# A change to a kernel

A Trainium2 kernel in raw Bass. Each change is traced through the code before it is run; then its result is given, and at the end why.

## The inputs

The reference program's inputs, by name, type and shape:

~~~text
x: float32 [8, 512, 512]
ctx_2048: float32 [8, 512, 1024]
mask_BxS2_fk1: float32 [8, 512]
L0_attn_pos: float32 [1023, 1, 512]
L0_attn_in_proj_weight: float32 [1536, 512]
L0_attn_in_proj_bias: float32 [1536]
L0_attn_pos_proj_weight: float32 [512, 512]
L0_attn_pos_proj_bias: float32 [512]
L0_attn_out_proj_weight: float32 [512, 512]
L0_attn_out_proj_bias: float32 [512]
L0_attn_r_w_bias: float32 [16, 32]
L0_attn_r_r_bias: float32 [16, 32]
L0_xattn_W_src: float32 [1024, 1024]
L0_xattn_b_src: float32 [1024]
L0_xattn_W_tgt: float32 [512, 512]
L0_xattn_b_tgt: float32 [512]
L0_xattn_W_out: float32 [512, 1024]
L0_xattn_b_out: float32 [512]
L0_ffn_w1: float32 [2048, 512]
L0_ffn_b1: float32 [2048]
L0_ffn_w2: float32 [512, 2048]
L0_ffn_b2: float32 [512]
~~~

## The kernel

This version passes the check below. Parts that the changes do not touch are left out, as marked.

~~~python
from contextlib import ExitStack
import concourse.bass as bass
from concourse import mybir
F32 = mybir.dt.float32
F16 = mybir.dt.float16
F8 = mybir.dt.float8e4
ALU = mybir.AluOpType
ACT = mybir.ActivationFunctionType
AX = mybir.AxisListType
P = 128
E = 512
KT = E // P
T = 8
B = 512
NB = B // P
# ... lines 16 to 19 left out
NBATCH = 8
H2, D2 = 8, 64
DV = D2 + 1
FF = 2048
FT = FF // P
WS = 64.0
# ... lines 26 to 31 left out
class Sems:
    def __init__(self, nc, ctx):
        self.nc, self.ctx = nc, ctx
    def __call__(self, name):
        return self.ctx.enter_context(self.nc.semaphore(name))
# ... lines 37 to 42 stand in the diff
    pool.tensor_tensor(vs[:, :], mv[:, 1:2], w.consts[:, 1:2], ALU.add).then_inc(done, 1)
    pool.wait_ge(done, at + 1)
    pool.tensor_tensor(out[:, 0:1], vs[:, :], w.consts[:, 0:1], ALU.pow).then_inc(done, 1)
# ... lines 46 to 49 left out
def identity(nc, pool, ident, made):
    pool.memset(ident[:, :], 0.0).then_inc(made, 1)
    pool.wait_ge(made, 1)
    pool.affine_select(out=ident[:, :], in_=ident[:, :], compare_op=ALU.not_equal, fill=1.0, base=0,
                       pattern=[[-1, P]], channel_multiplier=1).then_inc(made, 1)
def scale_rows(act, raw, step):
    act.activation(raw, raw, ACT.Copy, scale=WS).then_inc(step, 1)
def negated_high_rows(dve, rows, raw, step):
    dve.tensor_scalar(rows, raw, -1.0, None, ALU.mult).then_inc(step, 1)
def split_rows(dve, rows, raw, ident, step):
    dve.scalar_tensor_tensor(out=rows, in0=rows, scalar=ident[0:2, 1:2], in1=raw, op0=ALU.mult,
                             op1=ALU.add).then_inc(step, 1)
def prepare_a(nc, ctx, d, w):
    sb = lambda name, shape, dt: ctx.enter_context(nc.sbuf_tensor(name, shape, dt))
    sem = Sems(nc, ctx)
# ... lines 65 to 75 left out
    trb = [ctx.enter_context(nc.psum_tensor(f"pa_tr{i}", [P, 512], F32)) for i in range(4)]
# ... lines 77 to 79 left out
    made, zeroed, scaled = sem("a_made"), sem("a_zeroed"), sem("a_scaled")
    loaded = {n: sem(f"a_ld_{n}") for n in ("win0", "win1", "win2", "wo", "wp", "ws", "small")}
    tr_filled, tr_hi, tr_lo = sem("a_tr_filled"), sem("a_tr_hi"), sem("a_tr_lo")
    pos_filled, pos_ready, pb_ready = sem("a_pos_filled"), sem("a_pos_ready"), sem("a_pb_ready")
    g_filled, g_hi, g_lo, step = sem("a_g_filled"), sem("a_g_hi"), sem("a_g_lo"), sem("a_step")
# ... lines 85 to 92 left out
    with nc.Block() as block:
        @block.sync
        def _(sp):
# ... lines 96 to 102 left out
            for t in range(2):
                sp.dma_start(w.xn[t][:, :], d.x[t, 0:P, :]).then_inc(w.xn_ld[t], 16)
        @block.scalar
        def _(act):
# ... lines 107 to 117 left out
            for n, (name, _, hi, lo) in enumerate(jobs):
                if n == POS_AT:
                    act.wait_ge(pos_filled, 1)
                    act.activation(posT[:, :, :], posb[:, 0:KT * R].rearrange("p (k r) -> p k r", k=KT),
                                   ACT.Copy).then_inc(pos_ready, 1)
                if n == POS_AT + 2:
                    act.wait_ge(step, 3)
                    scale_rows(act, raw[:, 0:BG], scaled)
                if n == G_AT:
                    for i in range(2):
                        act.wait_ge(g_filled, i + 1)
                        act.activation(w.gT[0][:, 2 * i:2 * i + 2, :, :],
                                       gb[i][:, :].rearrange("p (k h r) -> p k h r", k=2, h=H1), ACT.Copy,
                                       scale=WS).then_inc(g_hi, 1)
                act.wait_ge(tr_filled, n + 1)
                src = trb[n % 4][:, :].rearrange("p (k o) -> p k o", k=4)
                act.activation(hi, src, ACT.Copy, scale=1.0 if lo is None else WS).then_inc(tr_hi, 1)
        @block.gpsimd
        def _(pool):
            identity(nc, pool, w.ident, made)
            pool.memset(w.ones[:, :], 1.0).then_inc(made, 1)
# ... lines 139 to 143 left out
        def _(pe):
# ... lines 145 to 168 left out
            pe.wait_ge(made, 2)
            seen = set()
            for n, (name, src, _, lo) in enumerate(jobs):
# ... lines 172 to 180 left out
                for k in range(4):
                    mm = pe.transpose(trb[n % 4][:, k * P:(k + 1) * P], src[:, k * P:(k + 1) * P], w.ident[:, :])
                mm.then_inc(tr_filled, 1)
        @block.vector
        def _(dve):
            def biases_and_projected_positions():
                dve.wait_ge(loaded["small"], 16 * 12)
                dve.wait_ge(zeroed, 2)
                for q in range(2):
                    dve.tensor_tensor(bqr2[:, :, q], bcols[:, 1, :], bcols[:, 2, :], ALU.add).then_inc(step, 1)
                dve.tensor_tensor(raw[:, 0:E], raw[:, 0:E], rww[:, :], ALU.add).then_inc(step, 1)
# ... lines 192 to 197 left out
                dve.wait_ge(step, 3)
                dve.sem_inc(pb_ready, 1)
            def position_weights():
                dve.wait_ge(g_filled, 3)
                dve.tensor_scalar(raw[:, BG:NROW], g0b[0:2, 0:256], WS, None, ALU.mult).then_inc(step, 1)
                for n in range(2):
                    dve.wait_ge(g_hi, n + 1)
                    dve.scalar_tensor_tensor(
                        out=w.gT[1][:, 2 * n:2 * n + 2, :, :].rearrange("p k h r -> p (k h r)"), in0=gb[n][:, :],
                        scalar=WS, in1=w.gT[0][:, 2 * n:2 * n + 2, :, :].rearrange("p k h r -> p (k h r)"),
                        op0=ALU.mult, op1=ALU.subtract).then_inc(g_lo, 1)
                dve.wait_ge(step, 6)
                negated_high_rows(dve, w.rows[:, BG:NROW], raw[:, BG:NROW], step)
                dve.wait_ge(step, 7)
                split_rows(dve, w.rows[:, BG:NROW], raw[:, BG:NROW], w.ident, step)
            for n, (name, _, hi, lo) in enumerate(jobs):
                if n == POS_AT:
                    biases_and_projected_positions()
                if n == POS_AT + 4:
                    dve.wait_ge(scaled, 1)
                    negated_high_rows(dve, w.rows[:, 0:BG], raw[:, 0:BG], step)
                if n == POS_AT + 8:
                    dve.wait_ge(step, 4)
                    split_rows(dve, w.rows[:, 0:BG], raw[:, 0:BG], w.ident, step)
# ... lines 222 to 224 left out
                src = trb[n % 4][:, :].rearrange("p (k o) -> p k o", k=4)
                if lo is None:
                    dve.sem_inc(tr_lo, 1)
                else:
                    dve.scalar_tensor_tensor(out=lo, in0=src, scalar=WS, in1=hi, op0=ALU.mult,
                                             op1=ALU.subtract).then_inc(tr_lo, 1)
def phase_a(nc, ctx, d, w):
    sb = lambda name, shape, dt: ctx.enter_context(nc.sbuf_tensor(name, shape, dt))
    sem = Sems(nc, ctx)
    pair = lambda name, shape: [sb(f"{name}_{x}", shape, F16) for x in ("hi", "lo")]
    q, k = w.q, w.k
    v = sb("v", [P, T, E], F32)
    bd = sb("bd", [P, T, H1, T], F32)
    pr = sb("pr", [P, T, H1, T], F32)
    prod = sb("prod", [P, T, E], F32)
    mx = sb("mx", [P, T, H1], F32)
    xT = pair("xT", [P, T, KT, P])
# ... lines 242 to 254 left out
    bank = lambda name: ctx.enter_context(nc.psum_tensor(name, [P, 512], F32))
    st_b, xt_b, ct_b = bank("st_b"), bank("xt_b"), bank("ct_b")
    pj_b = [bank(f"pj_b{i}") for i in range(2)]
    sm_b = [bank(f"sm_b{i}") for i in range(2)]
    om_b = bank("om_b")
    names = ("st_filled", "st_hi", "st_lo", "xt_filled", "xt_hi", "xt_lo", "ct_filled", "ct_hi", "ct_lo",
             "pj_filled", "pj_copied", "sm_filled", "sm_hi", "sm_lo", "om_filled", "om_used", "sc_prod", "sc_done",
             "av_prod", "av_done", "probs", "exped", "ln_stats", "ln_mv", "ln_rstd", "ln_done",
             "mk_scaled")
# ... lines 264 to 271 stand in the diff
    m_in = d.mask.rearrange("b (hs st p) -> b hs p st", hs=2, p=P)
    x_in = d.x.rearrange("t (nb p) e -> nb t p e", p=P)
    x1_o = w.x1_d.rearrange("t (nb p) e -> nb t p e", p=P)
    QUARTERS = 8 * NBATCH
    def slots(b, phase):
        for t in range(T):
            off = t + (8 if phase == "AV" else 0)
            yield t, 16 * b + off, off
    def has_transposes(b, off):
        return not (isinstance(b, int) and 16 * b + off + 4 >= QUARTERS)
    def bank4(bank):
        return bank[:, :].rearrange("p (j c) -> p j c", j=4)
    def cT_part(z, off):
        return cT[(off // 4) % 2][z][:, 4 * (off % 2):4 * (off % 2) + 4, (off % 4) // 2 * P:((off % 4) // 2 + 1) * P]
    with nc.Block() as block:
        @block.sync
        def _(sp):
            def load_context(b, off):
                wait_from(sp, s["st_filled"], 16 * b + off - 1)
                stand_alone(sp, alone["sp"])
                sp.dma_start(cn[off % 2][:, :], ctx_q[2 * b + off // 8, (off % 8) // 4, (off % 4) // 2, :,
                                                      off % 2, :]).then_inc(cn_ld[off % 2], 16)
            def load_mask(b, off):
# ... lines 295 to 298 left out
                with nc.allow_non_contiguous_dma(reason="a mask as a column"):
                    sp.dma_start(mk[(off // 4) % 2][:, :], m_in[2 * b + off // 8, (off % 8) // 4]).then_inc(
                        mk_ld[(off // 4) % 2], 16)
            def load_x(b, t):
                wait_from(sp, s["xt_filled"], 8 * b + t - 1)
                stand_alone(sp, alone["sp"])
                sp.dma_start(xn[t % 2][:, :], x_in[b, t]).then_inc(xn_ld[t % 2], 16)
            def store_stage(b, off):
# ... lines 307 to 310 left out
                for z in range(2):
                    if c < 2:
                        dst = kt_out[batch, z, :, 2 * c:2 * c + 2, hs * 256:(hs + 1) * 256]
                        src = stage[off % 2][z][:, :].rearrange("p (o s) -> p o s", o=2)
                    else:
                        dst = v_out[batch, z, 2 * hs + c - 2]
                        src = stage[off % 2][z][:, :]
                    sp.dma_start(dst, src).then_inc(st_out[off % 2], 16)
            def load_residual(b, t):
                sp.wait_ge(s["om_used"], 8 * b + max(t, 1))
                stand_alone(sp, alone["sp"])
                sp.dma_start(xres[t % 2][:, :], x_in[b, t]).then_inc(xres_ld[t % 2], 16)
            def store_x1(b, t):
                sp.wait_ge(s["ln_done"], 8 * b + t + 1)
                stand_alone(sp, alone["sp"])
                sp.dma_start(x1_o[b, t], x1[t % 2][:, :]).then_inc(x1_out[t % 2], 16)
            def s_phase(b, tail):
                for t, _, off in slots(b, "S"):
# ... lines 329 to 335 left out
                    if t < T - 1:
                        store_stage(b, off)
            def load_x_next(b, t):
                if not (isinstance(b, int) and b == NB - 1):
                    load_x(b + 1, t)
            def av_phase(b):
                load_x_next(b, 0)
                store_stage(b, T - 1)
                for t, _, off in slots(b, "AV"):
                    if has_transposes(b, off + 1):
                        load_context(b, off + 5)
                    if t < T - 1:
# ... lines 348 to 355 left out
            for i in range(2):
                sp.sem_inc(x1_out[i], 16)
# ... lines 358 to 360 left out
            for t in range(2, T):
# ... lines 362 to 365 left out
            with sp.Fori(0, NB - 1) as b:
                av_phase(b)
                s_phase(b + 1, True)
            if w.b_ld is not None:
                sp.wait_ge(s["sc_done"], 8 * NB)
                sp.dma_start(w.wt_n, d.tgt_w.rearrange("(o p) k -> p o k", p=P)).then_inc(w.b_ld["wt"], 16)
                sp.dma_start(w.wx_n, d.xout_w.rearrange("(o p) k -> p o k", p=P)).then_inc(w.b_ld["wx"], 16)
            av_phase(NB - 1)
# ... lines 374 to 382 stand in the diff
                i = (off // 4) % 2
                wait_from(pool, s["sm_lo"], 16 * b + off - 4)
                pool.wait_ge(mk_ld[i], 16 * (2 * b + off // 8 + 1))
# ... lines 386 to 404 left out
            with pool.Fori(0, NB - 1) as b:
                av_phase(b)
                s_phase(b + 1, True)
            av_phase(NB - 1)
            for t in (6, 7):
                norm_factors(NB - 1, t)
        @block.tensor
        def _(pe):
            def context_transposes(b, off):
                wait_from(pe, s["st_lo"], 16 * b + off)
                pe.wait_ge(cn_ld[off % 2], 16 * (8 * b + off // 2 + 1))
# ... lines 416 to 418 left out
            def x_transposes(b, t):
                wait_from(pe, s["xt_lo"], 8 * b + t)
                pe.wait_ge(xn_ld[t % 2], 16 * (4 * b + t // 2 + 1))
                for j in range(KT):
                    mm = pe.transpose(xt_b[:, j * P:(j + 1) * P], xn[t % 2][:, j * P:(j + 1) * P], w.ident[:, :])
# ... lines 424 to 440 left out
            def queries_keys(b, t):
# ... lines 442 to 445 left out
                rel = slice(T - 1 - t, 2 * T - 1 - t)
# ... lines 447 to 523 left out
        def _(act):
            def context_hi(b, off):
                act.wait_ge(s["st_filled"], 16 * b + off + 1)
                act.activation(cT_part(0, off), bank4(st_b), ACT.Copy).then_inc(s["st_hi"], 1)
            def x_hi(b, t):
                act.wait_ge(s["xt_filled"], 8 * b + t + 1)
                act.activation(xT[0][:, t, :, :], bank4(xt_b), ACT.Copy).then_inc(s["xt_hi"], 1)
            def context1_hi(b, t):
                act.wait_ge(s["ct_filled"], 8 * b + t + 1)
                act.activation(c1T[0][:, :, :], bank4(ct_b), ACT.Copy).then_inc(s["ct_hi"], 1)
            def copy_projection(b, c, t, dst, free):
                wait_from(act, *free)
                act.wait_ge(s["pj_filled"], 32 * b + c + 1)
                src = pj_b[c % 2]
                src = src[:, 0:P].rearrange("p (h r) -> p h r", h=H1) if dst is bd else src[:, :]
                act.activation(dst[:, t], src, ACT.Copy, scale=1.0 / WS).then_inc(s["pj_copied"], 1)
# ... lines 540 to 547 left out
            def stage_hi(b, off):
                n = 16 * b + off
                act.wait_ge(s["sm_filled"], n + 1)
                wait_from(act, st_out[off % 2], 32 * (8 * b + off // 2))
# ... lines 552 to 609 left out
        def _(dve):
            def low(dst, bank, hi, done, count, out):
                dve.wait_ge(done, count)
                dve.tensor_tensor(dst, bank, hi, ALU.subtract).then_inc(out, 1)
# ... lines 614 to 619 left out
            def stage_lo(b, off):
                scale = mks[(off // 4) % 2][:, off % 4 - 2:off % 4 - 1] if off % 4 >= 2 else 1.0 / WS
                hi, lo = stage[off % 2]
# ... lines 623 to 672 left out
            def residual_and_moments(b, t):
                n, i = 8 * b + t, t % 2
                dve.wait_ge(s["om_filled"], n + 1)
                dve.wait_ge(xres_ld[i], 16 * (4 * b + t // 2 + 1))
                dve.wait_ge(x1_out[i], 16 * (4 * b + t // 2 + 1))
# ... lines 678 to 695 left out
            def av_phase(b):
                last = isinstance(b, int) and b == NB - 1
# ... lines 698 to 717 left out
            for t in range(T):
# ... lines 719 to 722 left out
            with dve.Fori(0, NB - 1) as b:
                av_phase(b)
                s_phase(b + 1, True)
            av_phase(NB - 1)
            context1_lo(NB - 1, 7)
            for t in (6, 7):
                residual_and_moments(NB - 1, t)
def phase_b(nc, ctx, d, w):
    sb = lambda name, shape, dt: ctx.enter_context(nc.sbuf_tensor(name, shape, dt))
    sem = Sems(nc, ctx)
    pair = lambda name, shape: [sb(f"{name}_{x}", shape, F16) for x in ("hi", "lo")]
    wtT, wxT, w1T = pair("wtT", [P, KT, E]), pair("wxT", [P, 2 * KT, E]), pair("w1T", [P, KT, FF])
    w2T = sb("w2T", [P, FT, E], F8)
    rows_b = sb("rows_b", [2, E], F16)
    b2q = sb("b2q", [1, E], F16)
    b1, bt = sb("b1", [P, FT], F32), sb("bt", [P, 4], F32)
# ... lines 739 to 744 left out
    q1 = sb("q1", [P, H2, B], F16)
    q2 = sb("q2", [P, H2, B], F16)
    k2 = sb("k2", [P, H2, B], F16)
    k1 = sb("k1", [P, H2, B], F16)
    v_hi, v_lo = sb("v_hi", [P, 4, H2, DV], F16), sb("v_lo", [P, 4, E], F16)
    mz = sb("mz", [P, 8, DV], F16)
# ... lines 751 to 760 left out
    hq = sb("hq", [P, FT, B], F8)
    w1_n = [z[:, 2 * i:2 * i + 2, :].rearrange("p a b -> p (a b)").bitcast(F32) for z in x2T for i in range(2)]
    w2_n = [hq[:, 4 * i:4 * i + 4, :].rearrange("p a b -> p (a b)").bitcast(F32) for i in range(4)]
# ... lines 764 to 769 left out
    bank = lambda name: ctx.enter_context(nc.psum_tensor(name, [P, 512], F32))
    st_b = [bank(f"b_st{i}") for i in range(2)]
    sx_b = [bank(f"b_sx{i}") for i in range(2)]
    ff_b = [bank(f"b_ff{i}") for i in range(2)]
    av_b, mr_b = bank("b_av"), bank("b_mr")
    tq_b, om_b = [*st_b, mr_b, av_b], [*sx_b, *ff_b]
    names = ("xt_filled", "xt_hi", "xt_lo", "q_filled", "q_masked", "q_hi", "q_lo", "m_made", "sx_filled", "sx_max",
             "negm", "mr_filled", "mr_copied", "st_filled", "st_exp", "p_hi", "p_lo", "av_filled", "o_rden",
# ... lines 778 to 784 stand in the diff
    xr_ld = [sem(f"B_xr_ld{i}") for i in range(4)]
    out_st = [sem(f"B_out_st{i}") for i in range(4)]
    w1_ld, w2_ld = ([sem(f"B_{n}_ld{i}") for i in range(4)] for n in ("w1", "w2"))
    alone = {e: sem(f"B_alone_{e}") for e in ("sp", "dve", "pe", "act")}
    x1_in = w.x1_d.rearrange("b (tt p) e -> b p tt e", p=P)
    k_in = w.kT_d.rearrange("b z (h d) s -> b z d h s", h=H2)
# ... lines 791 to 793 left out
    col = lambda z, i: z[:, :, i * P:(i + 1) * P]
    bank4 = lambda z: z[:, :].rearrange("p (j c) -> p j c", j=4)
    jobs = [(w.wt_n[:, o_, :], col(wtT[0], o_), col(wtT[1], o_)) for o_ in range(4)]
# ... lines 797 to 803 stand in the diff
            def load_heads(b, first):
                if not first:
# ... lines 806 to 808 left out
                with nc.allow_non_contiguous_dma(reason="a mask as a column"):
                    sp.dma_start(mcol[:, :], m_col[b]).then_inc(s["m_ld"], 16)
# ... lines 811 to 817 stand in the diff
                    sp.dma_start(v_hi[:, st, :, 0:D2], v_in[b, 0][:, st, :].rearrange("p (h d) -> p h d", h=H2)
                                 ).then_inc(s["v_ld"], 16)
                sp.dma_start(v_lo[:, :, :], v_in[b, 1]).then_inc(s["v_ld"], 16)
            def load_x1(b, first):
                if not first:
# ... lines 823 to 825 left out
            def load_residual(b, tt, first):
                if not first:
# ... lines 828 to 830 left out
            def queries(b, g):
                sp.wait_ge(s["q_lo"], 4 * b + 2 * g + 2)
                stand_alone(sp, alone["sp"])
                for a in range(2):
                    rows, tiles = slice(a * D2, (a + 1) * D2), slice(2 * g, 2 * g + 2)
                    heads = slice(4 * g + a, 4 * g + 4, 2)
                    for dst in (q1[0:D2, heads, :], q1[D2:2 * D2, heads, :]):
                        sp.dma_start(dst, qn[0][rows, tiles, :]).then_inc(qs_ld[g], 16)
                    sp.dma_start(q2[0:D2, heads, :], qn[1][rows, tiles, :]).then_inc(qs_ld[g], 16)
# ... lines 840 to 843 left out
            def load_weights(n):
                if n >= 4:
                    sp.wait_ge(s["w1_filled"], n - 3)
                sp.dma_start(w1_n[n % 4], d.w1[n * P:(n + 1) * P, :]).then_inc(w1_ld[n % 4], 16)
                if n >= 4:
# ... lines 849 to 856 stand in the diff
            for n in range(4):
                load_weights(n)
            load_x1(1, False)
            sp.wait_ge(s["wq_filled"], 4)
            for tt in range(4):
                load_residual(0, tt, True)
            for n in range(4, FT):
                load_weights(n)
            load_heads(1, False)
            with sp.Fori(0, NBATCH - 2) as b:
                for g in range(2):
                    queries(b + 1, g)
# ... lines 869 to 874 left out
            last = NBATCH - 1
            for g in range(2):
                queries(last, g)
# ... lines 878 to 882 left out
                store(last, tt)
            for tt in range(4):
# ... lines 885 to 897 stand in the diff
                    for tt in range(4):
                        pool.wait_ge(s[l + "_mv"], 4 * b + tt + 1)
# ... lines 900 to 902 left out
        def _(pe):
            def transposes(bank, src, done):
                for j in range(4):
                    mm = pe.transpose(bank[:, j * P:(j + 1) * P], src[:, j * P:(j + 1) * P], w.ident[:, :])
                mm.then_inc(done, 1)
            def products(out, operands, bias, done, start=True):
                for n, (a, c) in enumerate(operands):
                    end = bias is None and done is not None and n == len(operands) - 1
                    mm = pe.matmul(out, a, c, start=(start and n == 0), stop=end)
                if bias is not None:
                    mm = pe.matmul(out, bias[0], bias[1], start=False, stop=True)
                if done is not None:
                    mm.then_inc(done, 1)
            def x1_transposes(b, first):
                pe.wait_ge(s["x_ld"], 16 * (b + 1))
                for tt in range(4):
                    if not first:
                        pe.wait_ge(s["ot_lo"], 4 * (b - 1) + tt + 1)
                    transposes(tq_b[tt], x1n[:, tt, :], s["xt_filled"])
            def queries(b, i):
                if i == 0:
                    pe.wait_ge(s["xt_lo"], 4 * b + 4)
                products(tq_b[i][:, :], [t for j in range(KT) for t in terms([col(z, i)[:, j] for z in wtT],
                                                                             [z[:, j, :] for z in x1T])],
                         None, s["q_filled"])
            def scores(b, h, half):
                for tt in (2 * half, 2 * half + 1):
                    if h or tt >= 2:
                        pe.wait_ge(s["sx_max"], 32 * b + 4 * h + tt - 1)
                    pe.matmul(sx_b[tt % 2][:, :], q1[:, h, tt * P:(tt + 1) * P], k1[:, h, :], start=True,
                              stop=True).then_inc(s["sx_filled"], 1)
            def maximum_row(b, h):
                pe.wait_ge(s["negm"], 8 * b + h + 1)
                for tt in range(4):
                    mm = pe.matmul(mr_b[0:DV, tt * P:(tt + 1) * P], mz[:, 4 * (h % 2) + tt, :], ident16[:, :],
                                   start=True, stop=True)
                mm.then_inc(s["mr_filled"], 1)
            def transposed_scores(b, h, half):
                for st in (2 * half, 2 * half + 1):
# ... lines 942 to 947 left out
                    pe.matmul(st_b[st % 2][:, :], k2[:, h, keys], q2[:, h, :], start=False,
                              stop=True).then_inc(s["st_filled"], 1)
            def values(b, h):
# ... lines 951 to 953 left out
                hi, lo = ph
                for tt in range(4):
                    dst = av_b[:, tt * DV:(tt + 1) * DV]
                    rows = slice(tt * P, (tt + 1) * P)
                    for st in range(4):
                        pe.matmul(dst, hi[:, st, rows], v_hi[:, st, h, :], start=(st == 0), stop=False)
                        pe.matmul(dst[:, 0:D2], hi[:, st, rows], v_lo[:, st, h * D2:(h + 1) * D2], start=False,
                                  stop=False)
# ... lines 962 to 971 stand in the diff
                    return weight_transposes(f)
                if f == 0:
                    pe.wait_ge(s["x2t_lo"], 4 * b + 4)
                if f >= 2:
                    pe.wait_ge(s["relu"], 16 * b + f - 1)
                products(ff_b[f % 2][:, :], [t for j in range(KT) for t in terms([col(z, f)[:, j] for z in w1T],
                                                                                 [z[:, j, :] for z in x2T])],
                         None, s["f1_filled"])
            def feed_forward2(b, tt):
                if b is None:
                    return
                if tt == 0:
                    pe.wait_ge(s["relu"], 16 * b + 16)
# ... lines 985 to 987 left out
                    stand_alone(pe, alone["pe"])
                products(ff_b[tt % 2][:, :], [(col(hq, tt)[:, f], w2T[:, f, :]) for f in range(FT)],
# ... lines 990 to 1000 stand in the diff
                    if h + 1 == H2 // 2:
                        pe.wait_ge(qs_ld[1], 96 * (b + 1))
                    if h + 1 < H2:
                        scores(b, h + 1, 0)
                    transposed_scores(b, h, 0)
                    if h == 1:
                        pe.wait_ge(s["v_ld"], 80 * (b + 1))
                    if h:
# ... lines 1009 to 1021 stand in the diff
                feed_forward2(ff, 2)
                feed_forward2(ff, 3)
                pe.wait_ge(s["o_norm"], 8 * b + 8)
                for tt in range(4):
                    transposes(tq_b[tt], o[:, tt, :], s["ot_filled"])
                for tt in range(4):
                    if tt >= 2:
# ... lines 1029 to 1035 stand in the diff
            def output_rest(b):
                pe.wait_ge(s["ot_lo"], 4 * b + 4)
                for tt in range(4):
# ... lines 1039 to 1044 stand in the diff
                    transposes(om_b[tt], x2[:, tt, :], s["x2t_filled"])
            for n, (src, _, _) in enumerate(jobs):
                if n in (0, 4):
                    pe.wait_ge(w.b_ld["wx" if n else "wt"], 16)
                if n >= 4:
                    pe.wait_ge(s["wq_lo"], n - 3)
# ... lines 1051 to 1068 stand in the diff
            x2_transposes(last)
            for f in range(FT):
                feed_forward1(last, f)
# ... lines 1072 to 1074 left out
        def _(act):
            def hi(dst, src, filled, count, done, scale=1.0):
                act.wait_ge(filled, count)
                act.activation(dst, src, ACT.Copy, scale=scale).then_inc(done, 1)
            def maximum_row(b, h):
                act.wait_ge(s["mr_filled"], 8 * b + h + 1)
                act.activation(q2[D2:DV, h, :], mr_b[D2:DV, :], ACT.Copy).then_inc(s["mr_copied"], 1)
            def normalize(l, b, tt):
                act.wait_ge(s[l + "_rstd"], 4 * (4 * b + tt) + 4)
                f = rstd[tt + (4 if l == "l3" else 0)]
# ... lines 1085 to 1093 stand in the diff
                act.wait_ge(s["f1_filled"], 16 * b + f + 1)
                stand_alone(act, alone["act"])
                act.activation(hq[:, f, :], ff_b[f % 2][:, :], ACT.Relu, bias=b1[:, f:f + 1], scale=1.0 / WS,
                               saturate=False).then_inc(s["relu"], 1)
            def exponentials(b, h, half):
                for st in (2 * half, 2 * half + 1):
# ... lines 1100 to 1102 left out
                    act.activation(pf[:, st, :], st_b[st % 2][:, :], ACT.Exp, bias=mbias[:, st:st + 1],
                                   scale=D2 ** -0.5).then_inc(s["st_exp"], 1)
            def exponentials_high(b, h, half):
# ... lines 1106 to 1108 left out
                hi(ph[0][:, part, :], pf[:, part, :], s["st_exp"], 32 * b + 4 * h + 2 * half + 2, s["p_hi"])
            def x1_hi(b):
                for tt in range(4):
                    hi(col(x1T[0], tt), bank4(tq_b[tt]), s["xt_filled"], 4 * b + tt + 1, s["xt_hi"])
            def queries_hi(b, i):
# ... lines 1114 to 1132 stand in the diff
                for tt in range(4):
                    hi(col(oT[0], tt), bank4(tq_b[tt]), s["ot_filled"], 4 * b + tt + 1, s["ot_hi"])
                if ff is not None:
                    normalize("l3", ff, 2)
                    normalize("l3", ff, 3)
            def x2_hi(b):
                for tt in range(4):
                    hi(col(x2T[0], tt), bank4(om_b[tt]), s["x2t_filled"], 4 * b + tt + 1, s["x2t_hi"])
            for z in range(2):
                act.dma_start(raw[z:z + 1, :], d.xout_b.rearrange("(a n) -> a n", a=1)).then_inc(s["rows_ld"], 16)
            act.dma_start(b2_n[:, :], d.b2.rearrange("(a n) -> a n", a=1)).then_inc(s["rows_ld"], 16)
            with nc.allow_non_contiguous_dma(reason="a bias as a column"):
                act.dma_start(b1[:, :], d.b1.rearrange("(o p) -> p o", p=P)).then_inc(s["cols_ld"], 16)
                act.dma_start(bt[:, :], d.tgt_b.rearrange("(o p) -> p o", p=P)).then_inc(s["cols_ld"], 16)
            for n, (_, high, _) in enumerate(jobs):
                hi(high, bank4(om_b[n % 4]), s["wq_filled"], n + 1, s["wq_hi"], WS)
            x1_hi(0)
# ... lines 1150 to 1156 stand in the diff
                for tt in range(3):
                    normalize("l2", b, tt)
# ... lines 1159 to 1166 stand in the diff
            for tt in range(4):
                normalize("l2", last, tt)
            x2_hi(last)
            for f in range(FT):
                relu(last, f)
# ... lines 1172 to 1174 left out
        def _(dve):
            def low(dst, bank, hi, done, count, out):
                dve.wait_ge(done, count)
                dve.tensor_tensor(dst, bank, hi, ALU.subtract).then_inc(out, 1)
            def weights_low(dst, bank, hi, done, count, out):
                dve.wait_ge(done, count)
                dve.scalar_tensor_tensor(out=dst, in0=bank4(bank), scalar=WS, in1=hi, op0=ALU.mult,
# ... lines 1182 to 1188 stand in the diff
                stand_alone(dve, alone["dve"])
                dve.bn_aggr(mv[i][:, :], stats[i % 4][:, :]).then_inc(s[l + "_mv"], 1)
            def masks(b):
# ... lines 1192 to 1196 left out
                dve.tensor_scalar(mrow[:, :], mrow[:, :], 1.0 / WS, None, ALU.mult).then_inc(s["m_made"], 1)
            def queries_masked(b, i):
                if i == 0:
                    dve.wait_ge(s["m_made"], 3 * b + 3)
                dve.wait_ge(s["q_filled"], 4 * b + i + 1)
                if i >= 2:
                    dve.wait_ge(s["q_lo"], 4 * b + i - 1)
                dve.scalar_tensor_tensor(out=qf[i % 2][:, :], in0=tq_b[i][:, :], scalar=bt[:, i:i + 1],
                                         in1=mrow[:, :], op0=ALU.add, op1=ALU.mult).then_inc(s["q_masked"], 1)
            def queries_low(b, i):
                low(qn[1][:, i, :], qf[i % 2][:, :], qn[0][:, i, :], s["q_hi"], 4 * b + i + 1, s["q_lo"])
            def maximum(b, h, half):
                for tt in (2 * half, 2 * half + 1):
                    dve.wait_ge(s["sx_filled"], 32 * b + 4 * h + tt + 1)
                    if h or tt:
                        dve.wait_ge(s["sx_max"], 32 * b + 4 * h + tt)
                    stand_alone(dve, alone["dve"])
                    dve.tensor_tensor_reduce(junk[:, :], sx_b[tt % 2][:, :], mneg[:, :], 1.0, NEG, ALU.add, ALU.max,
                                             mx[:, h % 2, tt:tt + 1]).then_inc(s["sx_max"], 1)
                if half:
                    dve.wait_ge(s["sx_max"], 32 * b + 4 * h + 4)
                    dve.tensor_scalar(mz[:, 4 * (h % 2):4 * (h % 2) + 4, D2], mx[:, h % 2, :], -1.0, None,
                                      ALU.mult).then_inc(s["negm"], 1)
# ... lines 1220 to 1223 left out
            def normalized(b, h):
                av = av_b[:, 0:4 * DV].rearrange("p (t c) -> p t c", t=4)
                dve.wait_ge(s["av_filled"], 8 * b + h + 1)
                dve.reciprocal(rden[:, h % 2, :], av[:, :, D2]).then_inc(s["o_rden"], 1)
                dve.wait_ge(s["o_rden"], 8 * b + h + 1)
                dve.tensor_tensor(o[:, :, h * D2:(h + 1) * D2], av[:, :, 0:D2],
                                  rden[:, h % 2, :].unsqueeze(2).to_broadcast([P, 4, D2]),
                                  ALU.mult).then_inc(s["o_norm"], 1)
            def feed_forward_sum(b, tt):
                if b is None:
# ... lines 1234 to 1238 left out
                dve.tensor_copy(f16o[i][:, :], ff_b[i][:, :]).then_inc(s["f2_used"], 1)
                dve.wait_ge(s["f2_used"], n + 1)
                dve.tensor_tensor(x2[:, tt, :], f16o[i][:, :], x2[:, tt, :], ALU.add).then_inc(s["f2_sum"], 1)
                dve.wait_ge(s["f2_sum"], n + 1)
# ... lines 1243 to 1251 stand in the diff
                    if h:
                        normalized(b, h - 1)
# ... lines 1254 to 1264 stand in the diff
                feed_forward_sum(ff, 2)
# ... lines 1266 to 1271 stand in the diff
            def residual(b, tt):
                n = 4 * b + tt
                dve.wait_ge(s["om_filled"], n + 1)
                dve.wait_ge(xr_ld[tt], 16 * (b + 1))
                dve.scalar_tensor_tensor(out=x2[:, tt, :], in0=om_b[tt][:, :], scalar=1.0 / WS,
                                         in1=x2[:, tt, :], op0=ALU.mult, op1=ALU.add).then_inc(s["om_used"], 1)
                dve.wait_ge(s["om_used"], n + 1)
                moments("l2", x2[:, tt, :], n, tt)
# ... lines 1280 to 1285 stand in the diff
            dve.tensor_scalar(bt[:, :], bt[:, :], WS, None, ALU.mult).then_inc(s["step"], 1)
            dve.wait_ge(s["rows_ld"], 16 * 3)
            dve.tensor_copy(b2q[:, :], b2_n[:, :]).then_inc(s["step"], 1)
            dve.tensor_scalar(raw[:, :], raw[:, :], WS, None, ALU.mult).then_inc(s["step"], 1)
            dve.wait_ge(s["step"], 3)
            negated_high_rows(dve, rows_b[:, :], raw[:, :], s["step"])
            dve.wait_ge(s["step"], 4)
# ... lines 1293 to 1319 stand in the diff
                residual(last, tt)
            x2_low(last)
# ... lines 1322 to 1325 left out
def decoder_layer(nc, d, stop_after=None):
    w = Names()
    w.x1_d = nc.dram_tensor("x1_scratch", [T, B, E], F32).ap() if stop_after is None else d.x1_d
    w.kT_d = nc.dram_tensor("kT_scratch", [NBATCH, 2, E, B], F16).ap() if stop_after is None else d.kT_d
    w.v_d = nc.dram_tensor("v_scratch", [NBATCH, 2, B, E], F16).ap() if stop_after is None else d.v_d
    with ExitStack() as both:
        keep = lambda ctx, name, shape, dt: ctx.enter_context(nc.sbuf_tensor(name, shape, dt))
        pair = lambda ctx, name, shape: [keep(ctx, f"{name}_{x}", shape, F16) for x in ("hi", "lo")]
        w.ident = keep(both, "ident", [P, P], F32)
        w.ones = keep(both, "ones", [P, 256], F16)
        w.consts = keep(both, "consts", [P, 5], F32)
        w.q = keep(both, "q", [P, T, E], F32)
# ... lines 1338 to 1343 stand in the diff
            w.woT = pair(a, "woT", [P, KT, E])
            w.wsT = pair(a, "wsT", [P, CT, 2 * E])
            w.gT = pair(a, "gT", [P, KT, H1, R])
            w.rows = keep(a, "rows", [2, NROW], F16)
            w.xn = [keep(a, f"xn{i}", [P, E], F32) for i in range(2)]
            w.xn_ld = [Sems(nc, a)(f"A_xn_ld{i}") for i in range(2)]
# ... lines 1350 to 1357 left out
_INS = {"x": "x", "ctx": "ctx_2048", "mask": "mask_BxS2_fk1", "pos": "L0_attn_pos", "in_w": "L0_attn_in_proj_weight",
# ... lines 1359 to 1361 left out
        "tgt_b": "L0_xattn_b_tgt", "xout_w": "L0_xattn_W_out", "xout_b": "L0_xattn_b_out", "w1": "L0_ffn_w1",
        "b1": "L0_ffn_b1", "w2": "L0_ffn_w2", "b2": "L0_ffn_b2"}
def kernel(**inputs):
# ... lines 1365 to 1375 left out
    d.out = nc.dram_tensor("out_0_dram", (T, B, E), F32, kind="ExternalOutput").ap()
    decoder_layer(nc, d)
    return _run(nc, [arrays], core_ids=[0]).results[0]["out_0_dram"]
~~~

## The check

Each version is built for the chip and then run in the instruction-level simulator with its race detector on. The run must end, and the outputs must be finite and agree with the reference within bounds. A version can fail by a data race, a semaphore race, a deadlock, NaN or inf, wrong values, a read of memory that it has not written, or a refusal by the build. The simulator fills memory that was never written with NaN and refuses most reads of bytes that still belong to an earlier tile.

## Change 1, to the kernel above

~~~diff
--- before.py
+++ after.py
@@ -37,6 +37,10 @@
 def wait_from(eng, sem, value):
     if not isinstance(value, int) or value > 0:
         eng.wait_ge(sem, value)
+def all_stored(sp, w):
+    for i in range(2):
+        sp.wait_ge(w.st_out[i], 16 * 2 * 8 * NBATCH // 2)
+        sp.wait_ge(w.x1_out[i], 16 * (NB * T // 2 + 1))
 def stand_alone(eng, sem):
     eng.sem_inc(sem, 1)
 def layer_norm_factors(pool, w, mv, vs, out, done, at):
@@ -264,8 +268,8 @@
     s = {n: sem("A_" + n) for n in names}
     alone = {e: sem(f"A_alone_{e}") for e in ("sp", "dve")}
     by2 = lambda n: [sem(f"A_{n}{i}") for i in range(2)]
-    xres_ld, cn_ld, mk_ld, st_out, x1_out = (by2(n) for n in ("xres_ld", "cn_ld", "mk_ld", "st_out", "x1_out"))
-    xn, xn_ld = w.xn, w.xn_ld
+    xres_ld, cn_ld, mk_ld = (by2(n) for n in ("xres_ld", "cn_ld", "mk_ld"))
+    xn, xn_ld, st_out, x1_out = w.xn, w.xn_ld, w.st_out, w.x1_out
     ctx_q = d.ctx.rearrange("b (hs st p) (kh k) -> b hs st p kh k", hs=2, st=2, kh=2)
     kt_out = w.kT_d.rearrange("b z (o p) s -> b z p o s", p=P)
     v_out = w.v_d.rearrange("b z (st p) o -> b z st p o", p=P)
@@ -374,9 +378,8 @@
             load_residual(NB - 1, 7)
             for t in range(5, 8):
                 store_x1(NB - 1, t)
-            for i in range(2):
-                sp.wait_ge(st_out[i], 32 * QUARTERS // 2)
-                sp.wait_ge(x1_out[i], 16 * (NB * T // 2 + 1))
+            if w.b_ld is None:
+                all_stored(sp, w)
         @block.gpsimd
         def _(pool):
             def scale_mask(b, off):
@@ -778,7 +781,7 @@
              "o_norm", "ot_filled", "ot_hi", "ot_lo", "om_filled", "om_used", "x2t_filled", "x2t_hi", "x2t_lo",
              "f1_filled", "relu", "f2_filled", "f2_used", "f2_sum", "l2_stats", "l2_mv", "l2_rstd", "l2_done",
              "l3_stats", "l3_mv", "l3_rstd", "l3_done", "x_ld", "m_ld", "k_ld", "v_ld",
-             "rows_ld", "cols_ld", "made", "step", "wq_filled", "wq_hi", "wq_lo", "w1_filled", "w1_hi", "w1_lo",
+             "rows_ld", "cols_ld", "made", "rows_made", "step", "wq_filled", "wq_hi", "wq_lo", "w1_filled", "w1_hi", "w1_lo",
              "w2_filled", "w2_done")
     s = {n: sem("B_" + n) for n in names}
     qs_ld = [sem(f"B_qs_ld{i}") for i in range(2)]
@@ -797,7 +800,6 @@
     jobs += [(w.wx_n[:, o_, k * 512:(k + 1) * 512], col(wxT[0][:, 4 * k:4 * k + 4, :], o_),
               col(wxT[1][:, 4 * k:4 * k + 4, :], o_)) for o_ in range(4) for k in range(2)]
     w2_dst = lambda n: col(w2T[:, 4 * (n % 4):4 * (n % 4) + 4, :], n // 4)
-    MADE = 6
     with nc.Block() as block:
         @block.sync
         def _(sp):
@@ -811,7 +813,9 @@
                 sp.dma_start(k1[0:D2, :, :], k_in[b, 0]).then_inc(s["k_ld"], 16)
                 sp.dma_start(k1[D2:2 * D2, :, :], k_in[b, 1]).then_inc(s["k_ld"], 16)
                 sp.dma_start(k2[0:D2, :, :], k_in[b, 0]).then_inc(s["k_ld"], 16)
-                if not first:
+                if first:
+                    sp.wait_ge(s["made"], 1)
+                else:
                     sp.wait_ge(s["av_filled"], 8 * b)
                     stand_alone(sp, alone["sp"])
                 for st in range(4):
@@ -849,8 +853,8 @@
                     sp.wait_ge(s["w2_filled"], n - 3)
                 sp.dma_start(w2_n[n % 4], d.w2[n // 4 * P:(n // 4 + 1) * P, n % 4 * 512:(n % 4 + 1) * 512]
                              ).then_inc(w2_ld[n % 4], 16)
+            all_stored(sp, w)
             load_x1(0, True)
-            sp.wait_ge(s["made"], MADE)
             load_heads(0, True)
             for g in range(2):
                 queries(0, g)
@@ -885,13 +889,7 @@
                 sp.wait_ge(out_st[tt], 16 * NBATCH)
         @block.gpsimd
         def _(pool):
-            pool.memset(k2[D2:P, :, :], 0.0).then_inc(s["made"], 1)
-            pool.memset(q2[D2:P, :, :], 0.0).then_inc(s["made"], 1)
-            pool.wait_ge(s["made"], 2)
-            pool.memset(k2[D2:D2 + 1, :, :], 1.0).then_inc(s["made"], 1)
-            pool.wait_ge(s["made"], 3)
             pool.memset(v_hi[:, :, :, D2:DV], 1.0).then_inc(s["made"], 1)
-            pool.memset(mz[:, :, :], 0.0).then_inc(s["made"], 1)
             pool.tensor_copy(ident16[:, :], w.ident[:, :]).then_inc(s["made"], 1)
             with pool.Fori(0, NBATCH) as b:
                 for l in ("l2", "l3"):
@@ -962,10 +960,11 @@
                         mm = pe.matmul(dst, lo[:, st, rows], v_hi[:, st, h, :], start=False, stop=(st == 3))
                 mm.then_inc(s["av_filled"], 1)
             def weight_transposes(n):
-                for src, ld, bank, name in ((w1_n, w1_ld, ff_b[0], "w1"), (w2_n, w2_ld, ff_b[1], "w2")):
+                for src, ld, bank, name, last_reader in ((w1_n, w1_ld, ff_b[n % 2], "w1", "w2_done"),
+                                                         (w2_n, w2_ld, ff_b[1 - n % 2], "w2", "w1_lo")):
                     pe.wait_ge(ld[n % 4], 16 * (n // 4 + 1))
                     if n:
-                        pe.wait_ge(s["w1_lo" if name == "w1" else "w2_done"], n)
+                        pe.wait_ge(s[last_reader], n)
                     transposes(bank, src[n % 4], s[name + "_filled"])
             def feed_forward1(b, f):
                 if b is None:
@@ -990,11 +989,6 @@
                          (w.ones[0:1, 0:P], b2q[:, :]), s["f2_filled"])
             def heads(b, ff):
                 feed_forward1(ff, 0)
-                pe.wait_ge(s["k_ld"], 48 * (b + 1))
-                pe.wait_ge(qs_ld[0], 96 * (b + 1))
-                scores(b, 0, 0)
-                scores(b, 0, 1)
-                feed_forward1(ff, 1)
                 pe.wait_ge(s["q_masked"], 4 * b + 4)
                 maximum_row(b, 0)
                 for h in range(H2):
@@ -1009,13 +1003,11 @@
                         values(b, h - 1)
                     if h + 1 < H2:
                         scores(b, h + 1, 1)
-                    if h:
-                        feed_forward1(ff, 2 * h)
+                    feed_forward1(ff, 2 * h + 1)
                     transposed_scores(b, h, 1)
                     if h + 1 < H2:
                         maximum_row(b, h + 1)
-                    if h:
-                        feed_forward1(ff, 2 * h + 1)
+                        feed_forward1(ff, 2 * h + 2)
                 feed_forward2(ff, 0)
                 feed_forward2(ff, 1)
                 values(b, H2 - 1)
@@ -1029,7 +1021,7 @@
                         if ff is not None:
                             pe.wait_ge(s["f2_used"], 4 * ff + tt + 1)
                         else:
-                            pe.wait_ge(s["w1_lo" if tt == 2 else "w2_done"], FT)
+                            pe.wait_ge(s["w2_done" if tt == 2 else "w1_lo"], FT)
                     products(om_b[tt][:, :], [t for j in range(KT) for t in terms([col(z, tt)[:, j] for z in x1T],
                                                                                   [z[:, j, :] for z in wxT])],
                              None, None)
@@ -1039,6 +1031,17 @@
                     products(om_b[tt][:, :], [t for j in range(KT) for t in terms(
                         [col(z, tt)[:, j] for z in oT], [z[:, KT + j, :] for z in wxT])],
                              (w.ones[0:2, 0:P], rows_b[:, :]), s["om_filled"], start=False)
+            def queries_and_first_scores(b, ff):
+                for i in range(3):
+                    queries(b, i)
+                if ff is not None:
+                    x2_transposes(ff)
+                    pe.wait_ge(s["x2t_lo"], 4 * ff + 2)
+                pe.wait_ge(s["k_ld"], 48 * (b + 1))
+                pe.wait_ge(qs_ld[0], 96 * (b + 1))
+                scores(b, 0, 0)
+                queries(b, 3)
+                scores(b, 0, 1)
             def x2_transposes(b):
                 for tt in range(4):
                     pe.wait_ge(s["l2_done"], 4 * b + tt + 1)
@@ -1051,18 +1054,14 @@
                 transposes(om_b[n % 4], src, s["wq_filled"])
             x1_transposes(0, True)
             pe.wait_ge(s["wq_lo"], len(jobs))
-            for i in range(4):
-                queries(0, i)
-            pe.wait_ge(s["made"], MADE)
+            queries_and_first_scores(0, None)
+            pe.wait_ge(s["rows_made"], 4)
+            pe.wait_ge(s["made"], 2)
             heads(0, None)
             with pe.Fori(0, NBATCH - 1) as b:
                 x1_transposes(b + 1, False)
                 output_rest(b)
-                queries(b + 1, 0)
-                queries(b + 1, 1)
-                x2_transposes(b)
-                queries(b + 1, 2)
-                queries(b + 1, 3)
+                queries_and_first_scores(b + 1, b)
                 heads(b + 1, b)
             last = NBATCH - 1
             output_rest(last)
@@ -1085,9 +1084,9 @@
                 act.activation(x2[:, tt, :], x2[:, tt, :], ACT.Identity, bias=f[:, 1:2],
                                scale=f[:, 0:1]).then_inc(s[l + "_done"], 1)
             def weights_high(n):
-                hi(col(w1T[0], n), bank4(ff_b[0]), s["w1_filled"], n + 1, s["w1_hi"], WS)
+                hi(col(w1T[0], n), bank4(ff_b[n % 2]), s["w1_filled"], n + 1, s["w1_hi"], WS)
                 act.wait_ge(s["w2_filled"], n + 1)
-                act.activation(w2_dst(n), bank4(ff_b[1]), ACT.Copy, saturate=False).then_inc(s["w2_done"], 1)
+                act.activation(w2_dst(n), bank4(ff_b[1 - n % 2]), ACT.Copy, saturate=False).then_inc(s["w2_done"], 1)
             def relu(b, f):
                 if b is None:
                     return weights_high(f)
@@ -1114,19 +1113,17 @@
                 hi(qn[0][:, i, :], qf[i % 2][:, :], s["q_masked"], 4 * b + i + 1, s["q_hi"])
             def heads(b, ff):
                 relu(ff, 0)
-                relu(ff, 1)
                 maximum_row(b, 0)
                 for h in range(H2):
                     exponentials(b, h, 0)
                     exponentials_high(b, h, 0)
-                    if h:
-                        relu(ff, 2 * h)
+                    relu(ff, 2 * h + 1)
                     exponentials(b, h, 1)
                     if h + 1 < H2:
                         maximum_row(b, h + 1)
                     exponentials_high(b, h, 1)
-                    if h:
-                        relu(ff, 2 * h + 1)
+                    if h + 1 < H2:
+                        relu(ff, 2 * h + 2)
                 if ff is not None:
                     normalize("l3", ff, 0)
                     normalize("l3", ff, 1)
@@ -1150,7 +1147,7 @@
             for i in range(4):
                 queries_hi(0, i)
             act.wait_ge(s["cols_ld"], 32)
-            act.wait_ge(s["made"], MADE)
+            act.wait_ge(s["rows_made"], 4)
             heads(0, None)
             with act.Fori(0, NBATCH - 1) as b:
                 x1_hi(b + 1)
@@ -1159,8 +1156,8 @@
                 queries_hi(b + 1, 0)
                 normalize("l2", b, 3)
                 queries_hi(b + 1, 1)
+                queries_hi(b + 1, 2)
                 x2_hi(b)
-                queries_hi(b + 1, 2)
                 queries_hi(b + 1, 3)
                 heads(b + 1, b)
             last = NBATCH - 1
@@ -1182,7 +1179,7 @@
                                          op1=ALU.subtract).then_inc(out, 1)
             def w1_low(ff, n):
                 if ff is None:
-                    weights_low(col(w1T[1], n), ff_b[0], col(w1T[0], n), s["w1_hi"], n + 1, s["w1_lo"])
+                    weights_low(col(w1T[1], n), ff_b[n % 2], col(w1T[0], n), s["w1_hi"], n + 1, s["w1_lo"])
             def moments(l, x, n, i):
                 dve.bn_stats(stats[i % 4][:, :], x).then_inc(s[l + "_stats"], 1)
                 dve.wait_ge(s[l + "_stats"], n + 1)
@@ -1243,9 +1240,6 @@
                 moments("l3", x2[:, tt, :], n, 4 + tt)
             def heads(b, ff):
                 w1_low(ff, 0)
-                maximum(b, 0, 0)
-                maximum(b, 0, 1)
-                w1_low(ff, 1)
                 for h in range(H2):
                     if h + 1 < H2:
                         maximum(b, h + 1, 0)
@@ -1254,11 +1248,10 @@
                     if h + 1 < H2:
                         maximum(b, h + 1, 1)
                     exponentials_low(b, h, 0)
-                    if h:
-                        w1_low(ff, 2 * h)
+                    w1_low(ff, 2 * h + 1)
                     exponentials_low(b, h, 1)
-                    if h:
-                        w1_low(ff, 2 * h + 1)
+                    if h + 1 < H2:
+                        w1_low(ff, 2 * h + 2)
                 feed_forward_sum(ff, 0)
                 feed_forward_sum(ff, 1)
                 normalized(b, H2 - 1)
@@ -1266,6 +1259,19 @@
                 feed_forward_sum(ff, 3)
                 for tt in range(4):
                     low(col(oT[1], tt), bank4(tq_b[tt]), col(oT[0], tt), s["ot_hi"], 4 * b + tt + 1, s["ot_lo"])
+            def queries_and_first_maximum(b, ff):
+                queries_masked(b, 0)
+                queries_masked(b, 1)
+                queries_low(b, 0)
+                queries_low(b, 1)
+                queries_masked(b, 2)
+                if ff is not None:
+                    x2_low(ff)
+                maximum(b, 0, 0)
+                queries_low(b, 2)
+                queries_masked(b, 3)
+                queries_low(b, 3)
+                maximum(b, 0, 1)
             def x1_low(b):
                 for tt in range(4):
                     low(col(x1T[1], tt), bank4(tq_b[tt]), col(x1T[0], tt), s["xt_hi"], 4 * b + tt + 1, s["xt_lo"])
@@ -1280,6 +1286,10 @@
             def x2_low(b):
                 for tt in range(4):
                     low(col(x2T[1], tt), bank4(om_b[tt]), col(x2T[0], tt), s["x2t_hi"], 4 * b + tt + 1, s["x2t_lo"])
+            for z in (k2[D2:P, :, :], q2[D2:P, :, :], mz[:, :, :]):
+                dve.memset(z, 0.0).then_inc(s["rows_made"], 1)
+            dve.wait_ge(s["rows_made"], 3)
+            dve.memset(k2[D2:D2 + 1, :, :], 1.0).then_inc(s["rows_made"], 1)
             for n, (_, high, lo) in enumerate(jobs):
                 weights_low(lo, om_b[n % 4], high, s["wq_hi"], n + 1, s["wq_lo"])
             dve.wait_ge(s["cols_ld"], 32)
@@ -1293,27 +1303,14 @@
             split_rows(dve, rows_b[:, :], raw[:, :], w.ident, s["step"])
             masks(0)
             x1_low(0)
-            dve.wait_ge(s["made"], MADE)
-            for g in (0, 2):
-                for i in (g, g + 1):
-                    queries_masked(0, i)
-                for i in (g, g + 1):
-                    queries_low(0, i)
+            queries_and_first_maximum(0, None)
             heads(0, None)
             with dve.Fori(0, NBATCH - 1) as b:
                 masks(b + 1)
                 x1_low(b + 1)
                 for tt in range(4):
                     residual(b, tt)
-                for i in (0, 1):
-                    queries_masked(b + 1, i)
-                for i in (0, 1):
-                    queries_low(b + 1, i)
-                x2_low(b)
-                for i in (2, 3):
-                    queries_masked(b + 1, i)
-                for i in (2, 3):
-                    queries_low(b + 1, i)
+                queries_and_first_maximum(b + 1, b)
                 heads(b + 1, b)
             last = NBATCH - 1
             for tt in range(4):
@@ -1338,6 +1335,7 @@
         w.k = keep(both, "k", [P, T, E], F32)
         w.wt_n, w.wx_n = w.q[:, 4:8, :], w.k[:, :, :].rearrange("p (o z) e -> p o (z e)", z=2)
         sem = Sems(nc, both)
+        w.st_out, w.x1_out = ([sem(f"A_{n}{i}") for i in range(2)] for n in ("st_out", "x1_out"))
         w.b_ld = {n: sem("B_ld_" + n) for n in ("wt", "wx")} if stop_after is None else None
         with ExitStack() as a:
             w.winT = pair(a, "winT", [P, KT, 3 * E])
~~~

### Trace

1. The hunks, in order.
- `all_stored(sp, w)`: waits on `st_out[0..1]` and `x1_out[0..1]`.
- phase_a names: `st_out` and `x1_out` come from `w`.
- phase_a end: the store waits run only if `w.b_ld is None`.
- phase_b names: `rows_made` is added and `MADE` removed.
- sync: the wait `made` 1 stands before the first `v_hi` loads; `all_stored` stands before `load_x1(0)`.
- gpsimd: loses the memsets of `k2`, `q2`, `mz`; keeps the `v_hi` column and `ident16`.
- tensor: `weight_transposes` alternates `ff_b[0]`/`ff_b[1]`; `heads` starts without its scores and spreads `feed_forward1`; `queries_and_first_scores` is new.
- scalar: banks, the `relu` order and the place of `x2_hi` change.
- vector: bank of `w1_low`, order in `heads`, `queries_and_first_maximum`, three zero memsets plus one.
- decoder_layer: four semaphores are made in `both`.

2. Counts of `all_stored`. `16 * 2 * 8 * NBATCH // 2` = 1024; the old `32 * QUARTERS // 2` with QUARTERS = 64 is 1024. `x1_out` is 16·(4·8/2+1) = 272, including the initial `sp.sem_inc(x1_out[i], 16)`. Both lists are made before `w.b_ld` on the stack that outlives both phases. Closed.

3. DRAM scratch. `x1_d`, `kT_d` and `v_d` are read by DMAs from sync only in the printed phase B code, all behind `all_stored(sp, w)`, which precedes `load_x1(0, True)` in the same queue. The full increments mean the data landed. Closed.

4. SBUF under stores still in flight. Phase A's `stage` and `x1` may still be read by DMA when phase B begins, and only sync waits. Does another engine write those bytes first? Early writers are the `wtT`/`wxT` copies, `k2`, `q2`, `mz`, the `v_hi` column, `ident16`, `raw`, `b2_n`, `b1`, `bt`, and the small rows made from them. Both phases start after the tensors of `both`, if addresses are stacked.
- Phase A: winT 24576, woT 8192, wsT with CT = 8 (four 128-wide transposes per half, two halves) 32768, gT 4096, xn 4096, plus `rows`; then v 16384, bd 4096, pr 4096, prod 16384, mx 512, xT 16384. That is 131584 plus `rows` before the left-out lines 242 to 254, where `stage` and `x1` appear to be allocated.
- Phase B: wtT 8192, wxT 16384, w1T 32768, w2T 8192, rows_b and b2q 2048, b1 and bt 80 = 67664. Then lines 739 to 744 (left out), q1, q2, k2, k1 32768, v_hi 4160, v_lo 4096, mz 1040: 109728 plus those six lines.

So `mz` ends below `stage` unless lines 739 to 744 exceed about 21 KiB. The places of `raw`, `b2_n` and `ident16` are left out. Printed sizes favour disjointness, but this stays the open risk.

5. Other writes into phase B's upper buffers, to `x1T`, `qf`, `x2T` and `hq`, follow an x1, key or weight load that sync issues after `all_stored`. For instance `x1_transposes` waits `x_ld` 16. Masks wait for their own load in the same way, `m_ld` being raised only in `load_heads`. Ordered.

6. Memsets. `rows_made`: three vector memsets reach 3, `dve.wait_ge(s["rows_made"], 3)`, then row 64 of `k2` gets 1.0, reaching 4. Readers: PE waits 4 before `heads(0)`, and ACT waits 4 before `maximum_row` writes `q2[D2:DV]`. DVE's own write of `mz[..., D2]` follows its wait for 3. The loads to `k2[0:D2]` and `q2[0:D2]` use partitions 0 to 63, the memsets 64 to 127. Scores use `q1` and `k1` only, each loaded on both halves. All are 16-bit SBUF writes, legal on VectorE. Closed.

7. `made`. Pool increments it at the `v_hi` memset, then at the `ident16` copy. Can the copy satisfy sync's wait for 1 first? The Trainium skill's PSUM page states that the GpSimdE queue is strict FIFO, but its GPSIMD page warns that cores may run ahead into the next instruction. Each core nevertheless does its share of the memset before its share of the copy, so the copy cannot be done on all eight cores before the memset is. Moreover the sync wait guards loads into columns 0 to 63, which do not overlap column 64. PE waits 2, the total, before `maximum_row` and `values`. Closed.

8. Weight banks. n = 0: w1 on ff0, w2 on ff1. n = 1: w1 on ff1 after `w2_done` 1 (w2 of n = 0 was there); w2 on ff0 after `w1_lo` 1. n = 15: w1 on ff1, w2 on ff0. ACT and DVE use the same parity, and `w1_lo` follows `w1_hi`, so both readers are covered. Afterwards `om_b[2]` = ff0 waits `w2_done` 16 and `om_b[3]` = ff1 waits `w1_lo` 16. Correct parity.

9. Count of the pieces: 0 first, then 2h+1 always and 2h+2 for h < 7. That is 0, 1, 2, ..., 15 on all three engines. On PE the second call lies inside `if h + 1 < H2`, so 16 never occurs.

10. Loop order for a cycle, h = 0, first batch. PE: transposes(0), row maximum 0, scores(1,0), transposed scores(0,0), scores(1,1), piece 1, transposed scores(0,1), row maximum 1, piece 2. Piece 1 needs `w2_done` 1 and `w1_lo` 1: ACT's `relu(None, 0)` and DVE's `w1_low(None, 0)` open their `heads`. Piece 2 needs `w2_done` 2, after ACT's exponentials(0,0), and `w1_lo` 2, after DVE's low(0,0); both feed on transposed scores(0,0), already issued. Middle h = 3 shifts piece numbers to 7 and 8 with the same relations; PE's wait `qs_ld[1]` 96 depends on `q_lo` 4, already passed. At h = 7 only piece 15 runs. No cycle among the printed waits.

11. With ff present, `feed_forward1` f = 2 waits `relu` 16b+1, from ACT's first line in `heads`; f = 3 waits 16b+2, from `relu(1)` after exponentials(0,0). `f1_filled` precedes each relu in PE order. Closed.

12. New head start, batch 0. PE fills st0, st1, mr, then waits `k_ld` 48 and `qs_ld[0]` 96 (six DMAs of 16). Sync's `queries(0, 0)` waits `q_lo` 2, and DVE issues low 0 and low 1 before anything depending on scores. Then `maximum(0,0)` needs `sx_filled` 2, low 2, masked 3 (PE's `queries(3)` follows scores), low 3. Sync's `queries(0, 1)` waits `q_lo` 4, which follows without needing `qs_ld[1]`. PE's scores for tt = 2, 3 wait `sx_max` 1 and 2. No cycle. The sx banks are free since PE waited `wq_lo` for all 12 jobs.

13. Batch b+1. Could `x2_hi` and query copies block one another? DVE: masked 0, 1, low 0, 1, masked 2, then `x2_low`. ACT: high 0, normalize 3, high 1, high 2, `x2_hi`, high 3. High 2 needs masked 2, which DVE issues before `x2_low`; `x2_low` needs `x2_hi`, which ACT issues before high 3. PE's `x2_transposes` waits `l2_done`, whose last normalize follows high 0, fed by query 0 already issued. Closed.

14. Bank reuse in that part. Scores take sx0 and sx1 after `x2t_lo` 4ff+2; those banks were `om_b[0]` and `om_b[1]`, whose ACT read precedes the DVE read by `x2t_hi`. DVE still reads ff0 and ff1, other banks. `feed_forward1` then waits `x2t_lo` 4ff+4. `transposed_scores` reuse of st0, st1 follows `q_masked` 4b+4; mr likewise.

15. Key loads. `k_ld` 48(b+2) for iteration b+1 must not be issued behind a sync wait that needs the later queries. `load_heads(1, False)` precedes the loop; the order in lines 869 to 874 is left out, but `queries(b + 1, g)` opens each trip, so heads for the next batch are issued in the trip before. No printed line contradicts it. `q1` overwrites wait `q_lo`, after all former PE readers in queue order; group 1 writes heads 4 to 7 while head 0 is read.

16. Weighing. Counts, bank parity, queue order and initialisation all close. The riskiest access is a phase B write outside sync over phase A's `stage` or `x1` while a store still reads them; the sums in step 4 place the printed early writes below those buffers, with `raw`, `b2_n` and `ident16` unseen. The riskiest printed access, scores into sx0 and sx1, closes by `pe.wait_ge(s["x2t_lo"], 4 * ff + 2)`. The forecast is a pass, a data race being the main alternative.

Verdict before the run: it passes the check (chance of passing: 71 in 100).

### Result

The version passed the check.

## Why change 1 passed

A near version failed with a data race:

~~~text
RaceCondition: Single-core race (core 0)
WRITE(v_hi) without proper synchronization with prior op WRITE(v_hi) which is Pool instruction #161, but this WRITE is only synchronized with Pool instructions through #160. The current op is SDMA packets on HWDGE queue of SP (qSPDynamicHW) engines 0,1,2,3,4,5,6,7,8,9,10,11,12,13,14,15 (#318 on engine 0).
The two writes touch different bytes of one aligned 4-byte SBUF block, which the hardware read-modify-writes as a unit.
Prior Instruction I-6178 :  PL Memset out=[dt.float16@v_hi_set+64:[[2080, 128], [65, 32]]] mode=Const constant=15360  update:S[B_made]++1
[cut]
~~~

From that version to this one:

~~~diff
--- before.py
+++ after.py
@@ -814,5 +814,7 @@
                 sp.dma_start(k1[D2:2 * D2, :, :], k_in[b, 1]).then_inc(s["k_ld"], 16)
                 sp.dma_start(k2[0:D2, :, :], k_in[b, 0]).then_inc(s["k_ld"], 16)
-                if not first:
+                if first:
+                    sp.wait_ge(s["made"], 1)
+                else:
                     sp.wait_ge(s["av_filled"], 8 * b)
                     stand_alone(sp, alone["sp"])
~~~

The easiest break was the first load of `v_hi` on sync. Pool fills column 64 of each 65-element fp16 row with `pool.memset(v_hi[:, :, :, D2:DV], 1.0).then_inc(s["made"], 1)`, and sync loads columns 0 to 63.

The bytes differ, but rows are 130 bytes long. The n-th filled element sits at byte 128 + 130n. For even n its aligned 4-byte block also holds column 0 of the next row; for odd n it holds column 63 of its own row. All 32 fills in a partition share a block with DMA data.

The near version lacks only the `if first:` wait. Its message names Pool's memset of `v_hi_set+64`, updating `B_made`, against the SP DMA, and says the 4-byte block is read-modify-written as a unit. That rule comes from the message.

Here `sp.wait_ge(s["made"], 1)` stands before the loads. The memset is Pool's first increment of `made`, so the count of 1 means it finished. The earlier kernel had `sp.wait_ge(s["made"], MADE)` ahead of `load_heads(0, True)`. Later batches need no such wait, since the memset runs once.

The trace in hindsight. The forecast was right. Step 7 decided it by tying `made` 1 to the memset. Its remark that the loads go to columns that "do not overlap column 64" is true of bytes but misses why the wait is needed: the two share aligned 4-byte blocks. So the ordering was closed while the real risk went unnamed, and step 16 ranked other accesses as riskiest.

The recounted sums hold: 131584, 109728, 1024 and 272. Step 4 rested on left-out lines and an inferred CT = 8; step 15 on left-out lines. The pass settles step 4's open doubt about stores still in flight for the simulator run; on a chip it is not run.

To carry over. When a change drops a wait between a Pool memset and a DMA into neighbouring fp16 columns of one SBUF tensor, compare aligned 4-byte blocks as well as bytes, because the race detector treats such a block as one unit.
